# A change to a kernel

A Trainium2 kernel in raw Bass. Each change is traced through the code before it is run; then its result is given, and at the end why.

## The inputs

From the reference program:

~~~python
kernel_name = 'mk_perceiver_d1_seqx_r2_65d08a'
~~~

The reference program's inputs, by name, type and shape:

~~~text
x: float32 [16, 64, 512]
ctx_1024: float32 [16, 1601, 512]
L0_xattn_Wq: float32 [512, 512]
L0_xattn_bq: float32 [512]
L0_xattn_Wk: float32 [512, 512]
L0_xattn_bk: float32 [512]
L0_xattn_Wv: float32 [512, 512]
L0_xattn_bv: float32 [512]
L0_attn_Wq: float32 [64, 512]
L0_attn_Wk: float32 [64, 512]
L0_attn_Wphi: float32 [64]
L0_attn_Wy_w: float32 [512, 512]
L0_attn_Wy_b: float32 [512]
L0_attn_We_w: float32 [512, 64]
L0_attn_We_b: float32 [512]
L0_ffn_gate_weight: float32 [8, 512]
L0_ffn_e_score_correction_bias: float32 [8]
L0_ffn_gate_proj: float32 [8, 256, 512]
L0_ffn_up_proj: float32 [8, 256, 512]
L0_ffn_down_proj: float32 [8, 512, 256]
~~~

## The kernel

This version passes the check below. Parts that the changes do not touch are left out, as marked.

~~~python
from contextlib import ExitStack
import concourse.bass as bass
from concourse import mybir
F32 = mybir.dt.float32
F32R = mybir.dt.float32r
I32 = mybir.dt.int32
ALU = mybir.AluOpType
ACT = mybir.ActivationFunctionType
AX = mybir.AxisListType
ds = bass.ds
LN_EPS = 1e-5
EPS_RHO = 1e-8
# ... lines 13 to 15 left out
P = 128
def perceiver_kernel(nc, x, ctx, ctx_t, wq, bq, wk, bk, wv_t, bv, wqk_t, wphi, wy_t, wy_b, we_t, we_b,
                     gate_t, gate_bias, gu_t, down_t, out):
    B, SQ, D = x.shape
    SK = ctx.shape[1]
    A = wphi.shape[0]
    E, _, I2 = gu_t.shape
    I = I2 // 2
    KD = D // P
    NP = B * SQ // P
    BP = P // SQ
    NCH = 4
    CW = -(-SK // NCH)
    NT = -(-SK // P)
    TAIL = SK - (NT - 1) * P
    GROUPS = [(0, 4), (4, 7), (7, 10), (10, 13)]
# ... lines 32 to 38 stand in the diff
    HALF = P // 2
    STAGE = ((0, 8), (8, 20))
    WHOLE = (5, 8)
    NTILE = STAGE[1][1]
    LOADS = []
    for lo_tile, hi_tile in STAGE:
        whole_tiles = WHOLE[len(LOADS) > 0]
        for i in range(lo_tile, hi_tile):
            LOADS += [i] * (1 if i - lo_tile < whole_tiles else 2)
    FIRST_B = LOADS.index(STAGE[1][0])
    NGU, NDN = 8, 7
    FAR = 8192.0
    DUMP = 2 * NP * P
    assert (B, SQ, D, A, NT, I) == (16, 64, 512, 64, 13, 256) and BP == 2
    def width(c):
        return min(CW, SK - c * CW)
    x_pairs = x.rearrange("(p b) s d -> p (b s) d", b=BP)
# ... lines 56 to 58 left out
    n3d = nc.dram_tensor("n3d", [NP * P, D], F32).ap()
    ys = nc.dram_tensor("ys", [DUMP + NTILE * P, D], F32).ap()
    with ExitStack() as stack:
        base = (nc.sbuf_base + 63) // 64 * 64
        cursor = [base]
        def place(name, shape, dt=F32, at=None):
            n = 4
            for s in shape[1:]:
                n *= s
            where = cursor[0] if at is None else at
            if at is None:
                cursor[0] += (n + 31) // 32 * 32
            return nc.alloc_sbuf_tensor_at(name, shape, dt, offset=where)
# ... lines 72 to 75 left out
        CHUNK = BP * KD * CW * 4
        at_keys = region(NCH * CHUNK)
        keys = place("keys", [P, NCH, BP * KD, CW], at=at_keys)
        gu_raw = [place(f"gu_raw{j}", [P, KD, I2], at=at_keys + 8192 * j) for j in range(2)]
        dn_raw = [place("dn_raw0", [P, I // P, D], at=at_keys + 32768), None,
                  place("dn_raw2", [P, I // P, D], at=at_keys + 36864), None,
                  place("dn_raw4", [P, I // P, D], at=at_keys + 28672)]
        xg = [place(f"xg{j}", [P, D], at=at_keys + 40960 + 2048 * j) for j in range(4)]
# ... lines 84 to 103 left out
        at_vals = region(BP * RING * D * 4)
        vals = place("vals", [P, RING, BP, D], at=at_vals)
        wq_sb = place("wq_sb", [P, KD, D], at=at_vals)
        wk_sb = place("wk_sb", [P, KD, D], at=at_vals + 8192)
        bq_rep = place("bq_rep", [P, KD, P], at=at_vals + 36864)
        bk_rep = place("bk_rep", [P, KD, P], at=at_vals + 32768)
        v_rep = place("v_rep", [P, D], at=at_vals + 34816)
        gu_raw += [place(f"gu_raw{j}", [P, KD, I2], at=at_vals + 8192 * (j - 2)) for j in (2, 3, 4)]
        dn_raw[1] = place("dn_raw1", [P, I // P, D], at=at_vals + 24576)
        dn_raw[3] = place("dn_raw3", [P, I // P, D], at=at_vals + 28672)
        dn_raw.append(place("dn_raw5", [P, I // P, D], at=at_vals + 36864))
        at_proj = region(4 * KD * D * 4)
        wv_hi = place("wv_hi", [P, KD, D], F32R, at=at_proj)
        wv_lo = place("wv_lo", [P, KD, D], F32R, at=at_proj + 8192)
        wv_raw = place("wv_raw", [P, KD, D], F32, at=at_proj + 8192)
        wy_hi = place("wy_hi", [P, KD, D], F32R, at=at_proj + 16384)
        wy_lo = place("wy_lo", [P, KD, D], F32R, at=at_proj + 24576)
        wy_raw = place("wy_raw", [P, KD, D], F32, at=at_proj + 24576)
        dn_raw.append(place("dn_raw6", [P, I // P, D], at=at_proj + 4096))
        gu_raw += [place(f"gu_raw{j}", [P, KD, I2], at=at_proj + 8192 * (j - 4)) for j in (5, 6, 7)]
        xt_f = [place("xt_f0", [P, KD, P], at=at_vals + 32768), place("xt_f1", [P, KD, P], at=at_proj)]
        got = [None, place("got1", [P, NP, D], at=at_proj + 16384)]
        at_plane = region(SQ * SQ * 4)
        plane = place("plane", [P, SQ * SQ], at=at_plane)
        got[0] = place("got0", [P, NP, D], at=at_plane)
# ... lines 129 to 131 left out
        rows = place("rows", [P, NP * D])
        rows3 = rows[:, :].rearrange("p (n d) -> p n d", d=D)
        at_probs = cursor[0]
        m_hi = place("m_hi", [P, KD, D], F32R, at=at_probs)
        m_lo = place("m_lo", [P, KD, D], F32R, at=at_probs + 8192)
# ... lines 137 to 145 left out
        for j, (name, n) in enumerate((("choice0", 4 * E), ("kept0", 4 * E), ("rank0", 4 * E), ("grp0", 4 * E // 2),
                                       ("grank0", 4 * E // 2), ("gmask0", 4 * E // 2), ("index0", 4 * E), ("higher0", 4))):
            early[name] = place(name, [P, n], at=at_probs + 128 * j)
        at_probs_t = cursor[0]
        probs_t = place("probs_t", [P, NT, P])
        x3t.append(place("x3t3", [P, KD, P], at=at_probs_t))
        x3t += x3t_mid + x3t_late
        o_sb = [place(f"o_sb{j}", [P, D], at=at_probs_t + 2048 * j) for j in range(2)]
        x_in = place("x_in", [P, D])
        norm = place("norm", [P, D])
        nt_hi = place("nt_hi", [P, KD, P], F32R)
        nt_lo = place("nt_lo", [P, KD, P], F32R)
        nt_f = place("nt_f", [P, KD, P])
        ew = place("ew", [P, SQ])
        q2 = place("q2", [P, SQ])
        k2 = place("k2", [P, SQ])
        mask = place("mask", [P, 2, NP, E])
        small = {"score": place("score", [P, NP * E])}
# ... lines 164 to 176 stand in the diff
        at_exs = region(4096)
# ... lines 178 to 189 stand in the diff
                        ("den1", 1), ("rden", 1)):
            small[name] = place(name, [P, n])
        small["gbias"] = place("gbias", [P, E])
        small["before"] = place("before", [P, E * E])
        small["expert_no"] = place("expert_no", [P, E])
        small["picked"] = place("picked", [P, (NP + 1) * E])
        lower = place("lower", [P, P])
        ones_sq = place("ones_sq", [P, P])
        gate_sb = place("gate_sb", [P, KD, E])
        row_i = place("row_i", [P, NTILE], I32)
        token_i = place("token_i", [P, NTILE], I32)
        expert_i = place("expert_i", [P, len(LOADS)], I32)
        w12 = place("w12", [P, 2 * NP])
        for name, n in (("choice1", 2 * E), ("grp1", E), ("grank1", E), ("gmask1", E), ("kept1", 2 * E), ("rank1", 2 * E),
                        ("index1", 2 * E), ("higher1", 2), ("s12", 2 * NP), ("wsum", NP), ("winv", NP),
                        ("score_m", 2 * NP * E)):
            small[name] = place(name, [P, n], at=at_late[0])
# ... lines 207 to 209 left out
        ps = stack.enter_context(nc.psum_tensor("ps", [P, 8, 512], F32))
        TRA, TRB, OUT, ACC = 4, 5, 6, 7
# ... lines 212 to 216 left out
        wv_in, wy_in, small_in = sem("wv_in"), sem("wy_in"), sem("small_in")
# ... lines 218 to 230 left out
        pool_const, bk_rep_ok, phi_ok, bwe_ok, vec_const = (sem("pool_const"), sem("bk_rep_ok"), sem("phi_ok"),
                                                            sem("bwe_ok"), sem("vec_const"))
# ... lines 233 to 248 left out
        n_tr, n_f, n_hi, n_lo, qk_mm, qk_ok, vy_mm, vy_ok = (sem("n_tr"), sem("n_f"), sem("n_hi"), sem("n_lo"),
                                                             sem("qk_mm"), sem("qk_ok"), sem("vy_mm"), sem("vy_ok"))
# ... lines 251 to 254 left out
        ex_tr, ex_t_ok, spread, prod, ew_red, ew_ok, den_mm, den_ok, rden_ok, part_mm, tmp_ok, x2_ok = (
            sem("ex_tr"), sem("ex_t_ok"), sem("spread"), sem("prod"), sem("ew_red"), sem("ew_ok"), sem("den_mm"),
            sem("den_ok"), sem("rden_ok"), sem("part_mm"), sem("tmp_ok"), sem("x2_ok"))
# ... lines 258 to 269 left out
        COUNT_BANK = (XT, ACC)
        LOGIT_BANK = (OUT, GU, TRB)
        IDS_BANK = (GU, OUT)
        SPREAD = [0, 1, 2, 3]
        X3_BANK = [ACC, TRB, ACC, TRA, GU, XT, ACC, TRA]
        LATE_SPREAD = [TRA, ACC, OUT, TRB]
        def loads_of(i):
            return [n for n, tile in enumerate(LOADS) if tile == i]
        def last_pair(t):
            return isinstance(t, int) and t == NP - 1
        def spread_bank(p, c):
            if last_pair(p):
# ... lines 282 to 287 left out
        def row(p):
            return rows[:, ds(p * D, D)]
# ... lines 290 to 299 left out
        def _(sp):
# ... lines 301 to 306 left out
            def load_keys(p, c):
                if not (isinstance(p, int) and p == 0):
                    sp.wait_ge(scored, p * NCH - NCH + c + 1)
                sp.dma_start(keys[:, c, :, 0:width(c)],
                             ctx_t_rows[:, ds(p * (BP * KD), BP * KD), c * CW:c * CW + width(c)]
                             ).then_inc(keys_in[c], 16)
            def load_vals(p, g):
# ... lines 314 to 319 left out
                for b in range(BP):
                    full = hi - lo if hi < NT else hi - lo - 1
                    start = (p * BP + b) * SK
# ... lines 323 to 419 left out
            sp.wait_ge(expert_ok, 2)
            for n in range(FIRST_B, len(LOADS)):
                e.append(expert_of(n))
                load_gu(n, e[n])
                if n > FIRST_B:
                    load_dn(n - 1, e[n - 1])
            load_dn(len(LOADS) - 1, e[len(LOADS) - 1])
            stored(NTILE - 1)
            for c in range(4):
                load_first(c)
                load_second(c)
            for t in range(NP):
                store_rows(t)
            sp.wait_ge(out_done, NP * 16)
        @block.gpsimd
# ... lines 435 to 446 stand in the diff
            pool.affine_select(out=bf, in_=bf, compare_op=ALU.is_gt, fill=0.0, base=0,
# ... lines 448 to 454 stand in the diff
                                       pattern=[[-2, 2], [-32, 4], [0, A]], channel_multiplier=1
                                       ).then_inc(pool_const, 1)
            v = small["low_rows"][:, :].rearrange("p (j r) -> p j r", j=4)
            pool.affine_select(out=v, in_=v, compare_op=ALU.not_equal, fill=-1.0, base=-LOW,
                               pattern=[[-32, 4], [-1, 4]], channel_multiplier=1).then_inc(pool_const, 1)
            pool.memset(lower[:], 1.0).then_inc(pool_const, 1)
            pool.memset(ones_sq[:], 1.0).then_inc(pool_const, 1)
            pool.memset(small["picked"][:], 0.0).then_inc(pool_const, 1)
            pool.iota(small["expert_no"][:], [[1, E]], base=0, channel_multiplier=0,
                      allow_small_or_imprecise_dtypes=True).then_inc(pool_const, 1)
            pool.wait_ge(pool_const, POOL_CONSTS + 4)
            pool.affine_select(out=lower[:], in_=lower[:], compare_op=ALU.is_gt, fill=0.0, base=0,
                               pattern=[[1, P]], channel_multiplier=-1).then_inc(pool_const, 1)
            def pair_inputs(p):
                if not (isinstance(p, int) and p == 0):
# ... lines 470 to 475 left out
            pool.wait_ge(small_in, 16 * 9)
# ... lines 477 to 481 left out
            pool.iota(small["iota_p"][:], [[1, HALF]], base=0, channel_multiplier=0,
                      allow_small_or_imprecise_dtypes=True).then_inc(plan_const, 1)
            pool.iota(small["half_at"][:], [[HALF, 24]], base=0, channel_multiplier=0,
                      allow_small_or_imprecise_dtypes=True).then_inc(plan_const, 1)
            pool.iota(small["chunk_at"][:], [[P, E + 1]], base=0, channel_multiplier=0,
                      allow_small_or_imprecise_dtypes=True).then_inc(plan_const, 1)
            pool.iota(small["dump_at"][:], [[HALF, 2 * NTILE]], base=DUMP, channel_multiplier=1,
                      allow_small_or_imprecise_dtypes=True).then_inc(plan_const, 1)
            for g in range(2):
                pool.iota(small[f"token_id{g}"][:], [[NP * P, 2], [P, NP]], base=-DUMP - P * STAGE[g][0], channel_multiplier=1,
                          allow_small_or_imprecise_dtypes=True).then_inc(plan_const, 1)
            wanted = small["wanted"][:, :].rearrange("p (n s) -> p n s", s=2)
# ... lines 494 to 528 left out
            scatter(7)
            for i in range(8, NTILE):
                if i + 5 < NTILE:
                    gather(i + 5)
                scatter(i)
        @block.scalar
        def _(act):
            for k in range(KD):
                act.dma_start(wk_sb[:, k, :], wk[k * P:(k + 1) * P, :]).then_inc(wqk_in[k], 16)
                if k == 0:
                    act.dma_start(small["bq_c"][:], bq).then_inc(bias_in, 16)
                    act.dma_start(small["bk_c"][:], bk).then_inc(bias_in, 16)
            act.dma_start(bv_b[:], bv.partition_broadcast(P)).then_inc(small_in, 16)
            act.dma_start(bwe_b[:], we_b.partition_broadcast(P)).then_inc(small_in, 16)
            act.dma_start(tmp[:], wy_b.partition_broadcast(P)).then_inc(small_in, 16)
            act.dma_start(small["gbias"][:], gate_bias.partition_broadcast(P)).then_inc(small_in, 16)
# ... lines 545 to 551 stand in the diff
                act.activation(out_ap, var_ap, ACT.Sqrt, bias=small["eps_ln"][:, 0:1]).then_inc(done, 1)
            act.wait_ge(ln1_stat, NP)
            root_of_var(small["sd1"][:], small["mv1"][:, :].rearrange("p (n t) -> p n t", t=2)[:, :, 1], ln1_sd)
            for m in range(KD):
                act.wait_ge(m_mm, m + 1)
                act.copy(m_hi[:, m, :], ps[:, m, :]).then_inc(m_hi_ok, 1)
            for t in range(NP):
                act.wait_ge(ln1_tr, t + 1)
                act.copy((x1t_hi if t < 4 else x1t_hi2)[:, :, (t % 4) * P:(t % 4 + 1) * P],
                         ps[:, OUT + t % 2, :].rearrange("p (k n) -> p k n", k=KD)).then_inc(ln1_hi, 1)
            act.wait_ge(wv_in, 16)
            act.copy(wv_hi[:], wv_raw[:]).then_inc(wsplit_hi, 1)
            act.wait_ge(wy_in, 16)
            act.copy(wy_hi[:], wy_raw[:]).then_inc(wsplit_hi, 1)
            act.wait_ge(pool_const, POOL_CONSTS)
            act.copy(sel[:], sel_f[:]).then_inc(sel_ok, 1)
            def exp_scores(p):
                if not (isinstance(p, int) and p == 0):
                    act.wait_ge(probs_tr, p * 4)
                    act.wait_ge(rinv_step, p * 2)
                act.wait_ge(ebias_ok, p + 1)
                if isinstance(p, int) and p == NP - 2:
                    act.wait_ge(logit_mm, 3)
                for c in range(NCH):
                    act.activation(probs[:, c * CW:c * CW + width(c)], ps[:, c, 0:width(c)], ACT.Exp,
                                   bias=small["ebias"][:, 0:1], accum_out=small["sums"][:, c:c + 1]
                                   ).then_inc(exp_done, 1)
            def copy_norm_t(p):
                act.wait_ge(n_tr, p + 1)
                v = ps[:, TRA, :].rearrange("p (k n) -> p k n", k=KD)
                act.copy(nt_f[:], v).then_inc(n_f, 1)
# ... lines 583 to 589 stand in the diff
                    full = hi - lo if hi < NT else hi - lo - 1
                    act.wait_ge(probs_tr, p * 4 + g + 1)
                    ins = act.copy(probs_t[:, lo:lo + full, :],
                                   ps[:, TRB, 0:full * P].rearrange("p (k n) -> p k n", n=P))
                    if hi == NT:
                        ins = act.copy(probs_t[0:TAIL, NT - 1, :], ps[0:TAIL, TRB, full * P:(full + 1) * P])
                    ins.then_inc(pt_act, 1)
            def root_half(p, h):
                if last_pair(p):
                    act.wait_ge((relu_act, relu_ok)[h], (1, 2 * NP - 1)[h])
                else:
                    act.wait_ge(relu_ok, p * 2 + h + 1)
                v = plane[:, h * 2048:(h + 1) * 2048]
                act.activation(v, v, ACT.Sqrt, bias=small["eps_rho"][:, 0:1]).then_inc(root_ok, 1)
            def relu_first(p):
                act.wait_ge(z_ok, p * 2 + 1)
                v = plane[:, 0:2048]
                act.activation(v, v, ACT.Relu).then_inc(relu_act, 1)
            def copy_o_t(p):
                act.wait_ge(o_tr, p + 1)
                act.copy(nt_hi[:], ps[:, TRA, :].rearrange("p (k n) -> p k n", k=KD)).then_inc(o_hi, 1)
            def exp_pairwise(p):
# ... lines 612 to 614 left out
                act.copy(ex_hi[:], ex[:]).then_inc(ex_hi_ok, 1)
            def root2(p):
                act.wait_ge(ln2_stat, p * 2 + 2)
                root_of_var(small["sd2"][:], small["mv2"][:, 1:2], ln2_sd)
            def root3(lo, hi):
                act.wait_ge(ln3_stat, hi)
                root_of_var(small["sd3"][:, lo:hi],
                            small["mv3"][:, :].rearrange("p (n t) -> p n t", t=2)[:, lo:hi, 1], ln3_sd)
            def copy_x3(t):
# ... lines 624 to 626 left out
                act.copy(x3t[t][:], x3_bank(t)).then_inc(x3_f, 1)
            def gate_score(g):
                lo, hi = SETS[g]
                act.wait_ge(logit_mm, hi)
                act.activation(small["score"][:, lo * E:hi * E], ps[:, LOGIT_BANK[g], 0:(hi - lo) * E], ACT.Sigmoid
                               ).then_inc(score_ok, 1)
            def copy_x(i):
# ... lines 634 to 640 left out
                act.copy(xt_f[i % 2][:], ps[:, XT, :].rearrange("p (k n) -> p k n", k=KD)).then_inc(xt_f_ok, 1)
# ... lines 642 to 646 left out
            def copy_ht(i):
# ... lines 648 to 650 left out
                act.copy(ht[i % 2][:], ps[:, HT, 0:I].rearrange("p (n q) -> p n q", q=P)).then_inc(ht_ok, 1)
            def evict_o(i):
# ... lines 653 to 655 left out
                act.copy(o_sb[i % 2][:], ps[:, O, :]).then_inc(o_ok, 1)
            def both(t, cross, pairwise):
# ... lines 658 to 671 left out
                if pairwise:
                    root_half(t - 1, 0)
                    root_half(t - 1, 1)
# ... lines 675 to 689 left out
            copy_probs_t(7, (1,))
            copy_vy(6)
            copy_x3(4)
            copy_x3(5)
            copy_probs_t(7, (3,))
            gate_score(1)
            root_half(6, 0)
            root_half(6, 1)
            exp_pairwise(6)
            copy_o_t(7)
            root2(7)
            copy_norm_t(7)
            copy_x(0)
            silu(0)
            copy_x(1)
            relu_first(7)
            root_half(7, 0)
            copy_ht(0)
            copy_vy(7)
            root_half(7, 1)
            root3(6, 7)
            copy_x(2)
            silu(1)
            exp_pairwise(7)
            evict_o(0)
            copy_ht(1)
            silu(2)
            copy_x(3)
            evict_o(1)
            copy_ht(2)
            copy_x(4)
            silu(3)
            evict_o(2)
            copy_x3(6)
            copy_ht(3)
            root3(7, 8)
            copy_x(5)
            silu(4)
# ... lines 728 to 737 left out
            evict_o(5)
            copy_ht(6)
            silu(7)
            evict_o(6)
            copy_ht(7)
            copy_x(8)
            evict_o(7)
            for i in range(8, NTILE):
                silu(i)
                if i + 1 < NTILE:
                    copy_x(i + 1)
                if i > 8:
                    evict_o(i - 1)
                copy_ht(i)
            evict_o(NTILE - 1)
# ... lines 753 to 764 stand in the diff
                ins = dve.tensor_scalar(bk_rep[:, k, :], bk_rep[:, k, :], sm["bk_c"][:, k:k + 1], None, ALU.mult)
            ins.then_inc(bk_rep_ok, 1)
            for t in range(NP):
                if t == 0:
                    dve.wait_ge(x_all_in, 16)
                elif t == NP // 2:
                    dve.wait_ge(x_all_in2, 16)
                dve.bn_stats(sm["st1"][:, 6 * t:6 * t + 6], rows3[:, t, :]).then_inc(ln1_rs, 1)
            for t in range(NP):
                dve.wait_ge(ln1_rs, t + 1)
                dve.bn_aggr(sm["mv1"][:, 2 * t:2 * t + 2], sm["st1"][:, 6 * t:6 * t + 6]).then_inc(ln1_stat, 1)
            dve.wait_ge(ln1_sd, 1)
            dve.reciprocal(sm["rs1"][:], sm["sd1"][:]).then_inc(ln1_rs, 1)
            dve.wait_ge(ln1_rs, NP + 1)
            for t in range(NP):
# ... lines 780 to 785 left out
            for t in range(NP):
# ... lines 787 to 789 left out
                elif t == 4:
                    dve.wait_ge(bias_mm, 1)
                    dve.tensor_copy(sm["kbias"][:], ps[:, TRB, :].rearrange("p (m n) -> p m n", n=P)[:, :, 0]
                                    ).then_inc(bias_ok, 1)
                elif t == 5:
                    dve.wait_ge(bias_mm, 2)
                    dve.tensor_copy(sm["c0"][:], ps[:, TRA, 0:1]).then_inc(bias_ok, 1)
# ... lines 797 to 799 left out
                dve.tensor_tensor(lo[:, :, at], ps[:, OUT + t % 2, :].rearrange("p (k n) -> p k n", k=KD),
# ... lines 801 to 803 left out
            for t in range(NP):
                dve.tensor_tensor_reduce(out=ex[:], in0=rows3[:, t, :],
                                         in1=v_rep[:], scale=1.0, scalar=0.0, op0=ALU.mult, op1=ALU.add,
                                         accum_out=sm["cq"][:, t:t + 1]).then_inc(cq_ok, 1)
                dve.wait_ge(cq_ok, t + 1)
            dve.tensor_scalar(sm["cq"][:], sm["cq"][:], sm["c0"][:, 0:1], None, ALU.add).then_inc(cq_ok, 1)
            for h in range(2):
                for m in range(KD):
                    dve.wait_ge(q_mm, h * KD + m + 1)
                    dve.tensor_scalar(rows3[:, 4 * h:4 * h + 4, m * P:(m + 1) * P],
                                      ps[:, 4 * h + m, :].rearrange("p (t n) -> p t n", t=4), sm["kbias"][:, m:m + 1], None,
# ... lines 815 to 819 left out
            dve.wait_ge(small_in, 16 * 9)
            dve.wait_ge(pool_const, POOL_CONSTS)
            dve.reduce_sum(sm["minus_low"][:], sm["low_rows"][:], AX.X).then_inc(low_rows_ok, 1)
            for b in range(BP):
                for g in range(2):
                    for at in (g * 2 + b, LOW + g * 2 + b):
                        dve.tensor_copy(phi_sel[b * A:(b + 1) * A, g, at:at + 1], sm["phi_c"][b * A:(b + 1) * A, :]
# ... lines 827 to 833 left out
            def row_max(p):
# ... lines 835 to 837 left out
                dve.tensor_tensor(sm["smax"][:], sm["mx1"][:], sm["cq"][:, ds(p, 1)], ALU.add).then_inc(max_step, 1)
# ... lines 839 to 841 left out
                dve.tensor_tensor(sm["ebias"][:], sm["cq"][:, ds(p, 1)], sm["smax"][:], ALU.subtract
                                  ).then_inc(ebias_ok, 1)
            def denominators(p):
                dve.wait_ge(den_mm, p + 1)
                dve.tensor_copy(sm["den"][:], ps[:, TRB, 0:1]).then_inc(den_ok, 1)
# ... lines 847 to 850 left out
            def finish_pair(p):
                dve.wait_ge(part_mm, p + 1)
                dve.scalar_tensor_tensor(out=tmp[:], in0=bwe_b[:], scalar=sm["den"][:, 0:1], in1=ps[:, OUT, :],
# ... lines 854 to 865 left out
            def copy_qk(p):
# ... lines 867 to 869 left out
                for b in range(BP):
                    dve.tensor_copy(q2[b * A:(b + 1) * A, :], ps[0:A, TRB, b * SQ:(b + 1) * SQ])
                    ins = dve.tensor_copy(k2[b * A:(b + 1) * A, :], ps[A:2 * A, TRB, b * SQ:(b + 1) * SQ])
                ins.then_inc(qk_ok, 1)
            def sum_half(p, h):
                dve.wait_ge(qk_ok, p + 1)
                n = SQ // 2
                z = plane[:, h * n * SQ:(h + 1) * n * SQ].rearrange("p (i j) -> p i j", j=SQ)
                dve.tensor_tensor(z, q2[:, h * n:(h + 1) * n].unsqueeze(2).to_broadcast([P, n, SQ]),
                                  k2[:, :].unsqueeze(1).to_broadcast([P, n, SQ]), ALU.add).then_inc(z_ok, 1)
# ... lines 880 to 889 left out
            def normalise(p):
# ... lines 891 to 896 left out
                dve.tensor_scalar(norm[:], ps[:, OUT, :], sm["rinv"][:, 0:1], None, ALU.mult).then_inc(attended_ok, 1)
# ... lines 898 to 901 left out
            def pairwise_softmax(p):
                dve.wait_ge(s16_mm, p + 1)
                v = ps[:, TRB, :].rearrange("p (i j) -> p i j", j=SQ)
                dve.reduce_max(sm["mx16"][:], v, AX.X).then_inc(s16_max, 1)
                dve.wait_ge(s16_max, p + 1)
                dve.tensor_tensor(ex[:, :].rearrange("p (i j) -> p i j", j=SQ), v,
                                  sm["mx16"][:, :].unsqueeze(2).to_broadcast([P, 8, SQ]), ALU.subtract
# ... lines 909 to 913 left out
            def add_x(p):
                dve.wait_ge(vproj, p + 1)
                dve.wait_ge(xb_ready, p + 1)
                dve.wait_ge(q_ready, p + 1)
                dve.tensor_tensor(row(p), ps[:, ACC, :], x_in[:], ALU.add).then_inc(x1_ok, 1)
            def stats2(p):
                wait_apart(dve, x1_ok, p + 1)
                dve.bn_stats(sm["st2"][:], row(p)).then_inc(ln2_stat, 1)
                wait_apart(dve, ln2_stat, p * 2 + 1)
                dve.bn_aggr(sm["mv2"][:], sm["st2"][:]).then_inc(ln2_stat, 1)
            def norm2(p):
                dve.wait_ge(ln2_sd, p + 1)
                dve.reciprocal(sm["rs2"][:], sm["sd2"][:]).then_inc(ln2_rs, 1)
                dve.wait_ge(ln2_rs, p + 1)
                dve.tensor_scalar(norm[:], row(p), sm["mv2"][:, 0:1], sm["rs2"][:, 0:1], ALU.subtract, ALU.mult
                                  ).then_inc(ln2_ok, 1)
            def gather_ex_t(p):
# ... lines 931 to 937 stand in the diff
                        ins = dve.tensor_copy(dst, src)
                ins.then_inc(ex_t_ok, 1)
            def products(p, lo, hi):
                for c in range(lo, hi):
                    dve.wait_ge(spread, p * NC8 + c + 1)
                    v = plane[:, c * 512:(c + 1) * 512]
                    dve.scalar_tensor_tensor(out=v, in0=v, scalar=-ROOT_EPS_RHO, in1=ps[:, spread_bank(p, c), :],
                                             op0=ALU.add, op1=ALU.mult).then_inc(prod, 1)
            def sum_products(p, half):
                dve.wait_ge(prod, p * NC8 + (half + 1) * NC8 // 2)
                h = SQ // 2
                dve.reduce_sum(ew[:, half * h:(half + 1) * h],
                               plane[:, half * h * SQ:(half + 1) * h * SQ].rearrange("p (i j) -> p i j", j=SQ),
# ... lines 951 to 958 stand in the diff
                for t in range(lo, hi):
                    dve.bn_aggr(sm["mv3"][:, 2 * t:2 * t + 2], sm["st3"][:, 6 * t:6 * t + 6]).then_inc(ln3_stat, 1)
            def inverse3(lo, hi, part):
                dve.wait_ge(ln3_sd, part)
                dve.reciprocal(sm["rs3"][:, lo:hi], sm["sd3"][:, lo:hi]).then_inc(ln3_rs, 1)
                dve.wait_ge(ln3_rs, part)
            def apply3(t):
                dve.wait_ge(x2_ok, t + 1)
                dve.tensor_scalar(rows3[:, t, :], rows3[:, t, :], sm["mv3"][:, 2 * t:2 * t + 1],
                                  sm["rs3"][:, t:t + 1], ALU.subtract, ALU.mult).then_inc(ln3_ok, 1)
            def restore(t):
                if t == 0:
                    dve.wait_ge(n3_out, 16 * NP)
                    dve.wait_ge(x3_tr, NP)
                dve.tensor_scalar(rows3[:, t, :], rows3[:, t, :], sm["sd3"][:, t:t + 1], sm["mv3"][:, 2 * t:2 * t + 1],
                                  ALU.mult, ALU.add).then_inc(restored, 1)
# ... lines 975 to 994 left out
            def pick(g):
# ... lines 996 to 1002 left out
                dve.wait_ge(pool_const, GATE_CONSTS)
# ... lines 1004 to 1037 left out
                dve.tensor_tensor(sm["after"][:], sm["base"][:, 0:E], sm["parts"][:, 0:E], ALU.add)
# ... lines 1039 to 1339 left out
        def _(pe):
# ... lines 1341 to 1347 left out
            def turn_rows(t):
# ... lines 1349 to 1351 left out
                for k in range(KD):
                    ins = pe.transpose(ps[:, OUT + t % 2, k * P:(k + 1) * P], rows3[:, t, k * P:(k + 1) * P], ident[:])
                ins.then_inc(ln1_tr, 1)
            def wk_bias(m):
                for k in range(KD):
                    ins = pe.matmul(ps[:, TRB, m * P:(m + 1) * P], wk_sb[:, k, m * P:(m + 1) * P], bq_rep[:, k, :],
# ... lines 1358 to 1361 left out
            pe.wait_ge(pool_const, POOL_CONSTS)
# ... lines 1363 to 1382 left out
            for h, (hi, lo) in enumerate(((x1t_hi, x1t_lo), (x1t_hi2, x1t_lo2))):
# ... lines 1384 to 1390 left out
                    ins.then_inc(q_mm, 1)
            def scores(p, chunks):
                if 0 in chunks:
                    pe.wait_ge(q_ready, p + 1)
                for c in chunks:
                    pe.wait_ge(keys_in[c], p * 16 + 16)
                    if isinstance(p, int) and p == 0:
                        pe.wait_ge(q_ok, c + 1)
                    elif isinstance(p, int) and p == 1:
                        pe.wait_ge(exp_done, c + 1)
                    else:
                        pe.wait_ge(prod, p * NC8 - 2 * NC8 + c + 5)
                    for k in range(KD):
                        for b in range(BP):
                            ins = pe.matmul(ps[b * SQ:(b + 1) * SQ, c, 0:width(c)],
# ... lines 1406 to 1423 stand in the diff
                for k in range(KD):
                    ins = pe.transpose(ps[:, TRA, k * P:(k + 1) * P], norm[:, k * P:(k + 1) * P], ident[:])
                ins.then_inc(n_tr, 1)
            def pairwise_qk(p):
                pe.wait_ge(n_f, p + 1)
                if isinstance(p, int) and p == NP - 3:
                    pe.wait_ge(x3_f, 2)
                if not (isinstance(p, int) and p == 0):
                    pe.wait_ge(den_ok, p * 2)
                else:
                    pe.wait_ge(pt_act, 2)
                for k in range(KD):
                    ins = pe.matmul(ps[:, TRB, 0:P], wqk_sb[:, k, :], nt_f[:, k, :], start=(k == 0),
                                    stop=(k == KD - 1))
                ins.then_inc(qk_mm, 1)
            def values_y(p):
# ... lines 1440 to 1445 left out
                for k in range(KD):
                    ins = split3(pe, ps[:, ACC, :], nt_hi[:, k, :], nt_lo[:, k, :], wy_hi[:, k, :], wy_lo[:, k, :],
# ... lines 1448 to 1471 left out
            def attend(p, g, tiles=None):
# ... lines 1473 to 1482 left out
                for n in range(lo, hi):
                    w = P if n < NT - 1 else TAIL
                    for b in range(BP):
                        ins = pe.matmul(ps[b * SQ:(b + 1) * SQ, OUT, :], probs_t[0:w, n, b * SQ:(b + 1) * SQ],
# ... lines 1487 to 1493 left out
                ins.then_inc(o_tr, 1)
            def pairwise_scores(p):
                if isinstance(p, int) and p == 0:
                    pe.wait_ge(phi_ok, 8)
                if not (isinstance(p, int) and p == NP - 1):
                    pe.wait_ge(pt_act, p * 2 + 4)
                for c in range(NC8):
                    if c % 4 == 0:
                        pe.wait_ge(root_ok, p * 2 + c // 4 + 1)
                    j = c % 4
                    ins = pe.matmul(ps[32 * j:32 * j + 32, TRB, :], phi_sel[:, c // 4, :],
                                    plane[:, c * 512:(c + 1) * 512], start=(c < 4), stop=(c >= 4))
                ins.then_inc(s16_mm, 1)
            def project(p):
                pe.wait_ge(o_hi, p + 1)
# ... lines 1509 to 1515 stand in the diff
                pe.wait_ge(o_lo, p + 1)
                for k in range(KD):
                    ins = pe.matmul(ps[:, ACC, :], nt_lo[:, k, :], wv_hi[:, k, :], start=False, stop=(k == KD - 1))
                ins.then_inc(vproj, 1)
            def turn_ex(p):
                pe.wait_ge(s16_exp, p + 1)
                for m in range(4):
                    ins = pe.transpose(ps[:, TRB, m * P:(m + 1) * P], ex[:, m * P:(m + 1) * P], ident[:])
                ins.then_inc(ex_tr, 1)
            def spread_ex(p, lo, hi):
# ... lines 1526 to 1532 stand in the diff
                        pe.wait_ge(exp_done, p * NCH + 2 * NCH)
                if isinstance(p, int) and p == 0:
                    pe.wait_ge(sel_ok, 1)
                back = 2 if isinstance(p, int) and p == NP - 2 else 4
                for c in range(lo, hi):
                    if c >= back:
                        pe.wait_ge(prod, p * NC8 + c - back + 1)
                    pe.matmul(ps[:, spread_bank(p, c), :], sel[:, c, :], ex_parts[:], start=True, stop=True).then_inc(spread, 1)
            def turn_x3(t):
                pe.wait_ge(ln3_ok, t + 1)
                free, count = {0: (x1_ok, NP - 2), 1: (den_ok, 2 * NP - 6), 2: (x3_f, 1), 3: (n_lo, NP - 2),
                               4: (exp_done, NP * NCH), 5: (exp_done, NP * NCH), 6: (prod, NP * NC8), 7: (prod, NP * NC8)}[t]
                pe.wait_ge(free, count)
                for k in range(KD):
                    ins = pe.transpose(ps[:, X3_BANK[t], k * P:(k + 1) * P], rows3[:, t, k * P:(k + 1) * P], ident[:])
# ... lines 1548 to 1561 left out
            def count(g):
                lo, hi = ((0, NA), (NA, NP))[g]
                T = hi - lo
                picked = small["picked"][:, lo * E:(hi + 1) * E]
# ... lines 1566 to 1574 left out
            def ids(g):
# ... lines 1576 to 1583 left out
                grid = small["grid"][:, 0:2 * T * n].rearrange("p (n i) -> p n i", i=n)
# ... lines 1585 to 1599 left out
            def gate_up(i):
# ... lines 1601 to 1609 left out
                for k in range(KD):
                    for j, n in enumerate(loads):
# ... lines 1612 to 1625 left out
            def down(i):
                pe.wait_ge(ht_ok, i + 1)
                loads = loads_of(i)
                for n in loads:
                    pe.wait_ge(dn_in[n % NDN], 16 * (n // NDN + 1))
                if i:
                    pe.wait_ge(o_ok, i)
                rows_each = P // len(loads)
                for k in range(I // P):
                    for j, n in enumerate(loads):
                        at = slice(j * rows_each, (j + 1) * rows_each)
                        ins = pe.matmul(ps[at, O, :], ht[i % 2][:, k, at], dn_raw[n % NDN][:, k, :], start=(k == 0),
                                        stop=(k == I // P - 1))
                ins.then_inc(down_mm, 1)
            def both(t, pairwise, ending):
                first_gate = isinstance(t, int) and t == NP - 2
# ... lines 1642 to 1648 stand in the diff
                    turn_x3(0)
                    turn_x3(1)
                scores(t, (3,))
                if first_gate:
                    turn_x3(2)
                if pairwise:
                    pairwise_qk(t - 1)
                if first_gate:
                    turn_x3(3)
                    logits(0)
                    logits(1)
                    logits(2)
                if pairwise:
                    values_y(t - 1)
                if first_gate:
                    logits(3)
                turn_probs(t, pairwise)
                attend(t, 0)
                attend(t, 1)
                if pairwise:
                    pairwise_scores(t - 1)
                attend(t, 2)
                if pairwise:
                    turn_ex(t - 1)
                attend(t, 3, (GROUPS[3][0], GROUPS[3][0] + 1))
                if pairwise:
                    spread_ex(t - 1, 0, 4)
                attend(t, 3, (GROUPS[3][0] + 1, NT))
                if pairwise:
# ... lines 1678 to 1684 stand in the diff
            with pe.Fori(LOOP, NP - 2) as t:
# ... lines 1686 to 1692 stand in the diff
            pairwise_qk(6)
            values_y(6)
            turn_probs(7, True, (0, 1))
            turn_x3(4)
            turn_x3(5)
            turn_probs(7, True, (2, 3))
            logits(4)
            logits(5)
            attend(7, 0)
            attend(7, 1)
            count(0)
            pairwise_scores(6)
            attend(7, 2)
            turn_ex(6)
            attend(7, 3, (GROUPS[3][0], GROUPS[3][0] + 1))
            spread_ex(6, 0, 2)
            attend(7, 3, (GROUPS[3][0] + 1, NT))
            ids(0)
# ... lines 1711 to 1717 stand in the diff
            pairwise_qk(7)
            gate_up(0)
            turn_x(1)
            spread_ex(6, 6, NC8)
# ... lines 1722 to 1728 stand in the diff
            turn_h(1)
            gate_up(2)
            turn_ex(7)
            spread_ex(7, 0, 4)
            turn_x(3)
            down(1)
            spread_ex(7, 4, NC8)
            turn_h(2)
# ... lines 1737 to 1745 stand in the diff
            logits(6)
            turn_x(5)
            down(3)
            logits(7)
            turn_h(4)
            gate_up(5)
            turn_x(6)
            down(4)
            count(1)
            turn_h(5)
            gate_up(6)
            turn_x(7)
            down(5)
            ids(1)
            turn_h(6)
# ... lines 1761 to 1773 left out
def kernel(**inputs):
# ... lines 1775 to 1780 left out
    arrays = {
# ... lines 1782 to 1794 left out
        "we_t": laid(i["L0_attn_We_w"].T),
# ... lines 1796 to 1808 left out
~~~

## The check

Each version is built for the chip and then run in the instruction-level simulator with its race detector on. The run must end, and the outputs must be finite and agree with the reference within bounds. A version can fail by a data race, a semaphore race, a deadlock, NaN or inf, wrong values, a read of memory that it has not written, or a refusal by the build. The simulator fills memory that was never written with NaN and refuses most reads of bytes that still belong to an earlier tile. The race detector takes semaphore waits and drains, with what follows from them, as order. Queue order serves between TensorE's matmuls and transposes, except in the row-tile case below; on another engine it does not order a compute instruction's write after an earlier compute instruction's read, whatever the distance. It also counts as data races, when nothing orders them, two engines on one PSUM bank and 32-partition quadrant, reads included; two matmuls from different row tiles of one tiling mode into one bank and quadrant; and two Pool instructions in which different Q7 cores both read or both write the same 16 partitions, the cores being counted from each operand's start partition. A wait on an engine's compute instruction covers its earlier compute instructions. Most reads of SBUF or PSUM bytes last written under another tensor's name are refused, padding included.

## Change 1, to the kernel above

~~~diff
--- before.py
+++ after.py
@@ -32,7 +32,7 @@
     RING = 10
     NC8 = SQ * SQ // 512
     LOW = 8
-    POOL_CONSTS = 14
+    POOL_CONSTS = 13
     GATE_CONSTS = POOL_CONSTS + 5
     SETS = ((0, 4), (4, 6), (6, 8))
     NA = 6
@@ -164,13 +164,13 @@
         small.update(early)
         small.update(plan)
         assert cursor[0] >= at_probs + 24576
-        vy = place("vy", [P, D])
+        right0 = place("right0", [P, D])
         at_late = [cursor[0]]
         q_cur = place("q_cur", [P, KD, P])
         late_end = cursor[0]
         bv_b = place("bv_b", [P, D])
         bwe_b = place("bwe_b", [P, D])
-        we2 = place("we2", [P, D])
+        right1 = place("right1", [P, D])
         wqk_sb = place("wqk_sb", [P, KD, P])
         sel = place("sel", [P, NC8, P], F32R)
         ex = place("ex", [P, 512])
@@ -178,12 +178,11 @@
         ex_hi = place("ex_hi", [P, 512], F32R, at=at_exs)
         ex_parts = place("ex_parts", [P, 512], F32R, at=at_exs + 2048)
         sel_f = place("sel_f", [P, NC8, P], at=at_exs)
-        ex_t = place("ex_t", [P, P])
-        ew_t = place("ew_t", [P, P])
+        left = place("left", [P, P])
         ident = place("ident", [P, P])
         phi_sel = place("phi_sel", [P, 2, 32])
         tmp = place("tmp", [P, D])
-        for name, n in (("ones", 2), ("bq_c", KD), ("bk_c", KD), ("kbias", KD), ("cq", NP), ("c0", 1), ("phi_c", 1),
+        for name, n in (("ones", 4), ("bq_c", KD), ("bk_c", KD), ("kbias", KD), ("cq", NP), ("c0", 1), ("phi_c", 1),
                         ("low_rows", 16), ("minus_low", 1), ("eps_ln", 1), ("eps_rho", 1), ("mx", NCH), ("mx1", 1), ("smax", 1), ("ebias", 1),
                         ("sums", NCH), ("ssum", 1), ("rinv", 1), ("st3", 6 * NP), ("mv3", 2 * NP), ("sd3", NP), ("rs3", NP), ("st1", 6 * NP), ("mv1", 2 * NP), ("sd1", NP),
                         ("rs1", NP), ("st2", 6), ("mv2", 2), ("sd2", 1), ("rs2", 1), ("mx16", 8), ("den", 1),
@@ -435,12 +434,11 @@
         def _(pool):
             pool.memset(ident[:], 0.0).then_inc(pool_const, 1)
             pool.memset(sel_f[:], 0.0).then_inc(pool_const, 1)
-            pool.memset(ex_t[:], 0.0).then_inc(pool_const, 1)
-            pool.memset(ew_t[:], 0.0).then_inc(pool_const, 1)
+            pool.memset(left[:], 0.0).then_inc(pool_const, 1)
             pool.memset(phi_sel[:], 0.0).then_inc(pool_const, 1)
             pool.memset(small["before"][:], 1.0).then_inc(pool_const, 1)
             pool.memset(small["low_rows"][:], 0.0).then_inc(pool_const, 1)
-            pool.wait_ge(pool_const, 7)
+            pool.wait_ge(pool_const, 6)
             pool.affine_select(out=ident[:], in_=ident[:], compare_op=ALU.not_equal, fill=1.0, base=0,
                                pattern=[[-1, P]], channel_multiplier=1).then_inc(pool_const, 1)
             bf = small["before"][:, :].rearrange("p (e f) -> p e f", e=E)
@@ -448,7 +446,7 @@
                                pattern=[[1, E], [-1, E]], channel_multiplier=0).then_inc(pool_const, 1)
             for low in range(2):
                 if low:
-                    pool.wait_ge(pool_const, 11)
+                    pool.wait_ge(pool_const, 10)
                 for b in range(BP):
                     v = sel_f[:, :, b * A:(b + 1) * A].rearrange("p (g j) a -> p g j a", j=4)
                     pool.affine_select(out=v, in_=v, compare_op=ALU.not_equal, fill=1.0, base=-b - LOW * low,
@@ -545,7 +543,7 @@
             act.dma_start(gate_sb[:], gate_t.rearrange("(k p) n -> p k n", p=P)).then_inc(gate_in, 16)
             act.dma_start(wqk_sb[:], wqk_t.rearrange("(k p) n -> p k n", p=P)).then_inc(small_in, 16)
             for b in range(BP):
-                act.dma_start(we2[b * A:(b + 1) * A, :], we_t).then_inc(small_in, 16)
+                act.dma_start((right1, right0)[b][b * A:(b + 1) * A, :], we_t).then_inc(small_in, 16)
                 act.dma_start(small["phi_c"][b * A:(b + 1) * A, :], wphi.rearrange("(a n) -> a n", n=1)
                               ).then_inc(small_in, 16)
             def root_of_var(out_ap, var_ap, done):
@@ -583,7 +581,8 @@
                 act.copy(nt_hi[:], v).then_inc(n_hi, 1)
             def copy_vy(p):
                 act.wait_ge(vy_mm, p + 1)
-                act.copy(vy[:], ps[:, ACC, :]).then_inc(vy_ok, 1)
+                act.copy(right0[0:SQ, :], ps[0:SQ, ACC, :]).then_inc(vy_ok, 1)
+                act.copy(right1[SQ:P, :], ps[SQ:P, ACC, :]).then_inc(vy_ok, 1)
             def copy_probs_t(p, groups=(1, 3)):
                 for g in groups:
                     lo, hi = GROUPS[g]
@@ -753,12 +752,14 @@
         @block.vector
         def _(dve):
             sm = small
-            dve.memset(sm["ones"][:], 1.0).then_inc(vec_const, 1)
+            for b in range(BP):
+                dve.memset(sm["ones"][b * SQ:(b + 1) * SQ, 2 * b:2 * b + 2], 1.0).then_inc(vec_const, 1)
+                dve.memset(sm["ones"][b * SQ:(b + 1) * SQ, 2 - 2 * b:4 - 2 * b], 0.0).then_inc(vec_const, 1)
             dve.memset(sm["eps_ln"][:], LN_EPS).then_inc(vec_const, 1)
             dve.memset(sm["eps_rho"][:], EPS_RHO).then_inc(vec_const, 1)
             dve.memset(bk_rep[:], 1.0).then_inc(vec_const, 1)
             dve.memset(bq_rep[:], 1.0).then_inc(vec_const, 1)
-            dve.wait_ge(vec_const, 5)
+            dve.wait_ge(vec_const, 8)
             dve.wait_ge(bias_in, 32)
             for k in range(KD):
                 dve.tensor_scalar(bq_rep[:, k, :], bq_rep[:, k, :], sm["bq_c"][:, k:k + 1], None, ALU.mult)
@@ -931,7 +932,7 @@
                 dve.wait_ge(ex_tr, p + 1)
                 for b in range(BP):
                     for par in range(2):
-                        dst = ex_t[b * SQ:(b + 1) * SQ, b * SQ:(b + 1) * SQ].rearrange(
+                        dst = left[b * SQ:(b + 1) * SQ, b * SQ:(b + 1) * SQ].rearrange(
                             "p (g j m s) -> p g j m s", g=2, j=4, m=4)[:, :, :, :, par]
                         src = ps[par * SQ:(par + 1) * SQ, TRB, :].rearrange(
                             "p (m j r) -> p r j m", m=4, j=4)[:, b:b + 3:2, :, :]
@@ -951,8 +952,9 @@
                                AX.X).then_inc(ew_red, 1)
             def place_sums(p):
                 dve.wait_ge(ew_red, p * 2 + 2)
+                dve.wait_ge(den_mm, p + 1)
                 for b in range(BP):
-                    ins = dve.tensor_copy(ew_t[b * A:(b + 1) * A, b * SQ:(b + 1) * SQ], ew[b * A:(b + 1) * A, :])
+                    ins = dve.tensor_copy(left[(1 - b) * A:(2 - b) * A, b * SQ:(b + 1) * SQ], ew[b * A:(b + 1) * A, :])
                 ins.then_inc(ew_ok, 1)
             def stats3(lo, hi):
                 dve.wait_ge(st3_ok, hi)
@@ -1406,18 +1408,23 @@
                                             q_cur[:, k, b * SQ:(b + 1) * SQ], keys[:, c, b * KD + k, 0:width(c)],
                                             start=(k == 0), stop=(k == KD - 1))
                     ins.then_inc(scored, 1)
-            def first_part(p):
+            def sum_exps(p):
                 pe.wait_ge(ex_t_ok, p + 1)
                 if last_pair(p):
                     pe.wait_ge(prod, NP * NC8)
-                pe.matmul(ps[:, TRB, 0:2], ex_t[:], small["ones"][:], start=True, stop=True).then_inc(den_mm, 1)
+                for b in range(BP):
+                    ins = pe.matmul(ps[b * SQ:(b + 1) * SQ, TRB, 0:2], left[:, b * SQ:(b + 1) * SQ],
+                                    small["ones"][:, 2 * b:2 * b + 2], start=True, stop=True)
+                ins.then_inc(den_mm, 1)
+            def mix(p):
                 if not (isinstance(p, int) and p == NP - 1):
                     pe.wait_ge(attended_ok, p + 2)
-                pe.wait_ge(vy_ok, p + 1)
-                pe.matmul(ps[:, OUT, :], ex_t[:], vy[:], start=True, stop=False)
-            def second_part(p):
+                pe.wait_ge(vy_ok, p * 2 + 2)
                 pe.wait_ge(ew_ok, p + 1)
-                pe.matmul(ps[:, OUT, :], ew_t[:], we2[:], start=False, stop=True).then_inc(part_mm, 1)
+                for b, right in enumerate((right0, right1)):
+                    ins = pe.matmul(ps[b * SQ:(b + 1) * SQ, OUT, :], left[:, b * SQ:(b + 1) * SQ], right[:],
+                                    start=True, stop=True)
+                ins.then_inc(part_mm, 1)
             def norm_t(p):
                 pe.wait_ge(ln2_ok, p + 1)
                 pe.wait_ge(o_lo, p + 1)
@@ -1509,7 +1516,7 @@
                 if isinstance(p, int) and p == 0:
                     pe.wait_ge(wsplit_lo, 1)
                 else:
-                    pe.wait_ge(vy_ok, p)
+                    pe.wait_ge(vy_ok, p * 2)
                 for k in range(KD):
                     pe.matmul(ps[:, ACC, :], nt_hi[:, k, :], wv_hi[:, k, :], start=(k == 0), stop=False)
                     pe.matmul(ps[:, ACC, :], nt_hi[:, k, :], wv_lo[:, k, :], start=False, stop=False)
@@ -1526,7 +1533,7 @@
                 if lo == 0:
                     pe.wait_ge(ex_parts_ok, p + 1)
                     if last_pair(p):
-                        pe.wait_ge(vy_ok, NP)
+                        pe.wait_ge(vy_ok, 2 * NP)
                         pe.wait_ge(x2_ok, NP - 1)
                         pe.wait_ge(ex_t_ok, NP)
                     else:
@@ -1642,7 +1649,7 @@
                 scores(t, (0, 1))
                 scores(t, (2,))
                 if ending:
-                    second_part(t - 2)
+                    mix(t - 2)
                 if pairwise:
                     norm_t(t - 1)
                 if first_gate:
@@ -1678,7 +1685,7 @@
                     spread_ex(t - 1, 4, NC8)
                 turn_attended(t)
                 if pairwise:
-                    first_part(t - 1)
+                    sum_exps(t - 1)
                 project(t)
             both(0, False, False)
             both(1, True, False)
@@ -1686,7 +1693,7 @@
                 both(t, True, True)
             both(NP - 2, True, True)
             scores(7, (0, 1))
-            second_part(5)
+            mix(5)
             scores(7, (2,))
             norm_t(6)
             scores(7, (3,))
@@ -1711,7 +1718,7 @@
             turn_attended(7)
             spread_ex(6, 2, 4)
             project(7)
-            first_part(6)
+            sum_exps(6)
             spread_ex(6, 4, 6)
             norm_t(7)
             turn_x(0)
@@ -1722,7 +1729,7 @@
             values_y(7)
             turn_h(0)
             gate_up(1)
-            second_part(6)
+            mix(6)
             turn_x(2)
             down(0)
             pairwise_scores(7)
@@ -1737,9 +1744,9 @@
             gate_up(3)
             turn_x(4)
             down(2)
-            first_part(7)
+            sum_exps(7)
             turn_x3(6)
-            second_part(7)
+            mix(7)
             turn_h(3)
             gate_up(4)
             turn_x3(7)
~~~

### Trace

1. The diff, in order.
- `POOL_CONSTS` goes from 14 to 13, which shifts `GATE_CONSTS`.
- SBUF: `vy` becomes `right0`, `we2` becomes `right1`, `ex_t` and `ew_t` become one `left`, and `ones` widens from 2 to 4 columns.
- Pool: one memset fewer; the inner waits go from 7 to 6 and from 11 to 10.
- ACT: `we_t` is loaded into half of `right1` and half of `right0`; `copy_vy` becomes two copies with two increments of `vy_ok`.
- DVE: four memsets of `ones`, with `vec_const` 8; `gather_ex_t` and `place_sums` write `left`; `place_sums` also waits on `den_mm`.
- PE: `first_part`/`second_part` become `sum_exps` (bank TRB) and `mix` (bank OUT), each two 64-column matmuls. The `vy_ok` waits are doubled. The call sites are renamed in place.

2. Constant counts. Pool issues 6 memsets, then two selects (`ident`, `before`), making 8. The first `low` trip adds 2 (one per b), making 10, which matches `wait_ge(pool_const, 10)`. The second trip gives 12 and `low_rows` gives 13 = `POOL_CONSTS`. Four more give 17, which matches `POOL_CONSTS + 4`, and `lower` makes 18 = `GATE_CONSTS`. On DVE the memsets are 4 + 2 + 2 = 8, which matches `wait_ge(vec_const, 8)`. Any `vec_const` waits on other engines are in left-out lines. The DMA count on `small_in` is unchanged.

3. Space. `left` replaces two 512-byte tensors, and `ones` goes from 8 to 16 bytes inside a 32-byte slot. The total shrinks.

4. Is the algebra right? For b=0, `left[:, 0:64]` has ex of batch 0 in rows 0-63 and, from `left[(1 - b) * A:(2 - b) * A, ...]`, ew of batch 0 in rows 64-127. `right0` has `vy` rows 0-63 from `copy_vy` and `we_t` in rows 64-127, because `(right1, right0)[1]` is `right0`. For b=1, ex is in rows 64-127 and ew in rows 0-63; `right1` has `we_t` in 0-63 and `vy` in 64-127. Both products are the wanted sum.
 In `sum_exps`, `ones` columns 0:2 are 1 on rows 0-63 and 0 below; columns 2:4 are the reverse. The ew half is therefore multiplied by zero. At p=0 that half holds the Pool memset's zeros, and later an old finite ew, so no NaN arises there.

5. Are the operands legal? Matmul outputs start at partitions 0 and 64, K is 128 and N is 2 or 512 fp32, which is one bank. The two matmuls are column tiles of one bank in different quadrants, which the Trainium skill's PSUM page treats as independent zero regions. `start=True` on each clears only its own quadrants.

6. `left` written while read? `place_sums(p)` writes the ew half, which `sum_exps(p)` reads; the new `dve.wait_ge(den_mm, p + 1)` orders them. `gather_ex_t(p)` overwrites the ex half that `mix(p - 1)` reads. It waits on `ex_tr` p+1, from `turn_ex(p)`. In `both(t)`, `mix(t - 2)` is issued before `turn_ex(t - 1)`; in the tail `mix(5)` precedes `turn_ex(6)` and `mix(6)` precedes `turn_ex(7)`. MATMULs complete in program order by the TensorE page, so every trip is covered.

7. Can the new `den_mm` wait deadlock? `sum_exps(t - 1)` stands behind `turn_attended(t)`, which depends on DVE's `normalise(t)`. The DVE calling order is in left-out lines, so whether `place_sums(t - 1)` precedes `normalise(t)` cannot be seen. It stays open, with no finding on it.

8. `vy_ok` values. `copy_vy(p)` brings it to 2p+2. `mix` waits `p * 2 + 2`, `project` waits `p * 2` (copies through p-1), and the last `spread_ex` waits 16. These agree.

9. Is `right0`/`right1` overwritten before `mix` has read it? The old read of `vy` was in `first_part`; it now sits at the later `second_part` position. `copy_vy(p)` has one wait, `act.wait_ge(vy_mm, p + 1)`, met by `values_y(p)`. It protects `mix(p - 1)` only if that matmul is issued before `values_y(p)`.
- First loop trip t=2: `mix(0)` comes after `scores(t, (2,))`, and `values_y(1)` comes later. Covered.
- Middle trip t=4: `mix(2)` comes before `values_y(3)`. Covered.
- Tail, p=6: `mix(5)` comes before `values_y(6)`. Covered.
- Tail, p=7: the PE order is `sum_exps(6)`, `spread_ex(6, 4, 6)`, `norm_t(7)`, ..., `pairwise_qk(7)`, `gate_up(0)`, `turn_x(1)`, `spread_ex(6, 6, NC8)`, `values_y(7)`, `turn_h(0)`, `gate_up(1)`, `mix(6)`. Here `values_y(7)` is ahead of `mix(6)`. Not covered.

10. Following p=7. `values_y(7)` raises `vy_mm` to 8. ACT then runs `right0[0:SQ, :]` and `right1[SQ:P, :]` with pair 7's values. `mix(6)` still has to read pair 6's values from the same bytes. Its own waits are `vy_ok` 14, `attended_ok` 8 and `ew_ok` 7; `vy_ok` 14 is satisfied by `copy_vy(6)` and holds nothing back on ACT. In the old code `first_part(6)` read `vy` at the place of `sum_exps(6)`, before `values_y(7)`, so the same wait sufficed.

11. Does an earlier ACT wait cover `mix(6)`? ACT runs `relu_first(7)`, `root_half(7, 0)`, `copy_ht(0)`, `copy_vy(7)`. `copy_ht(0)` can follow `turn_h(0)`, which is issued ahead of `mix(6)`. `root_half(7, 0)` waits on `relu_act`, and `relu_first(7)` waits on `z_ok` 15, from DVE's `sum_half(7, 0)`. Its printed wait is `qk_ok`, met after `pairwise_qk(7)`, also ahead of `mix(6)`. Only a DVE order with `finish_pair(6)` before `sum_half(7, 0)` would give cover, and that order is left out; no printed line supplies it. Nothing printed on ACT waits for `part_mm` 7.

12. Bank OUT. `mix(p)` keeps `attended_ok` p+2 before writing OUT, and starts fresh with `start=True`, no longer depending on an earlier partial sum. `finish_pair` waits `part_mm` p+1. This closes.

13. Weighing. The fault met on the printed lines is ACT's write of `right0`/`right1` in `copy_vy(7)` against PE's read in `mix(6)`, unordered. Wrong values for pair 6 would be its consequence, but the race detector would report first. The unseen DVE order leaves a smaller chance of deadlock at `place_sums`, or of accidental cover. The forecast is a data race.

Verdict before the run: it fails with a data race (chance of passing: 7 in 100).

### Result

The version failed with a data race.

~~~text
RaceCondition: Single-core race (core 0)
READ(right0_167) without proper synchronization with prior op WRITE(right0_167) which is Activation instruction #179, but this READ is only synchronized with Activation instructions through #175.
Prior Instruction I-1520 : ACT TensorCopy wait:S[vy_mm]>=8 out=[dt.float32@right0_167_set:[[512, 64], [1, 512]]] in=[dt.float32@ps_set+3584:[[4096, 64], [1, 512]]]  update:S[vy_ok]++1
Current Instruction I-4212 :  PE Matmult wait:S[ew_ok]>=7 out=[dt.float32@ps_set+3072:[[4096, 64], [1, 512]]] in=[dt.float32@right0_167_set:[[512, 128], [1, 512]], dt.float32@left_178_set:[[128, 128], [1, 64]]] start_tensor_calc=True stop_tensor_calc=True tile_size=(128, 64) tile_position=(0, 0) 
~~~

## Trying a fix

Steps 9 and 10 found this: the ACT write waiting `vy_mm` >= 8 is `copy_vy(7)`, the PE read waiting `ew_ok` >= 7 is `mix(6)`. A repair must hold both copies until `part_mm` reaches 7; moving `mix(6)` instead risks the unseen DVE order.

~~~diff
--- before.py
+++ after.py
@@ -582,4 +582,6 @@
             def copy_vy(p):
                 act.wait_ge(vy_mm, p + 1)
+                if last_pair(p):
+                    act.wait_ge(part_mm, p)
                 act.copy(right0[0:SQ, :], ps[0:SQ, ACC, :]).then_inc(vy_ok, 1)
                 act.copy(right1[SQ:P, :], ps[SQ:P, ACC, :]).then_inc(vy_ok, 1)
~~~

`part_mm` 7 comes from the second matmul of `mix(6)` and so covers both reads; earlier pairs are ordered by `vy_mm`. The new risk is a deadlock. Of ACT's later work, `root_half(7, 1)` feeds `pairwise_scores(7)`, behind `mix(6)`, and `root3(6, 7)` likely needs pair 6 finished. Nothing printed makes `mix(6)` need ACT past `copy_vy(7)`. Left-out waits and a hidden second fault leave some doubt; a pass is expected. Chance of passing: 88 in 100.

The patched version passed the check.

The run confirms that ordering `copy_vy(7)` after `mix(6)` removes the race and that the new wait does not deadlock; the patched version was not run on a chip. It cures the fault. It gives up letting ACT's copy, and `root_half(7, 1)` behind it, run ahead of `mix(6)`. "A repair must hold both copies" is too strong: issuing `mix(6)` before `values_y(7)` would also order them, though that was not run and the DVE order that it would meet is left out. The remarks on DVE order and `root3(6, 7)` guess at left-out lines.

## Why change 1 failed

The check takes semaphore waits as order, and a wait on an engine's compute instruction covers that instruction and its earlier compute instructions, but not its later ones. Before the change, `first_part(6)` read `vy` ahead of `values_y(7)`, so the copy's `vy_mm` wait covered the read.

A chip could be harmed: the Trainium skill's architecture page says that engines run in parallel and synchronise only through semaphores, so pair 6 could be mixed with pair 7's values (not run).

The trace in hindsight. Steps 9 and 10 decided it. Step 11 left open whether an unseen DVE order covered the read; the result settles that it did not. Step 7's doubt about `place_sums` rested on left-out lines; the patched version keeps that wait and passes, so it is no deadlock in this check.

To carry over. When a change moves a buffer's read later in one engine's stream, check at every call site, the unrolled tail included, that the next writer on another engine waits for that read or for something ordered after it; a wait that covered the old position may be met before the new one.
